# Interleaving pick transposes and spread matmuls per half on the tensor engine in the dense/spread phase, with a smaller share of destination rows gathered by DMA

A Trainium2 kernel in raw Bass, reviewed for correctness before it was run.

## The reference

~~~python
import numpy as np
import jax
import jax.numpy as jnp
def _softmax(x, axis=-1):
    return jax.nn.softmax(x, axis=axis)
def _gelu(x):
    return jax.nn.gelu(x, approximate=True)
def _silu(x):
    return jax.nn.silu(x)
def _sigmoid(x):
    return jax.nn.sigmoid(x)
def _layernorm(x, axis=-1, eps=1e-05):
    m = jnp.mean(x, axis=axis, keepdims=True)
    v = jnp.var(x, axis=axis, keepdims=True)
    return (x - m) / jnp.sqrt(v + eps)
def _scatter_add(tgt, idx, src, axis=0):
    return tgt.at[idx].add(src)
def _segment_sum(src, seg, n):
    return jax.ops.segment_sum(src, seg, n)
kernel_name = 'mk_gnn_preln_d2_gnn_r64_7dc5a7'
def setup_inputs(seed: int=0):
    np.random.seed(seed)
    _w = jnp.asarray
    def _rec_inputs():
        import jax
        import jax.numpy as jnp
        _gk = jax.random.key(seed)
        x = -0.0009044 + 1 * jax.random.normal(jax.random.fold_in(_gk, 1), (100000, 32), jnp.float32)
        src = jax.random.randint(jax.random.fold_in(_gk, 2), (50000,), 0, 100000, jnp.int32)
        dst = jax.random.randint(jax.random.fold_in(_gk, 3), (50000,), 0, 100000, jnp.int32)
        _o = jnp.argsort(dst, stable=True)
        src = src[_o]
        dst = dst[_o]
        edge_attr_32 = 0.000196303 + 1.00016 * jax.random.normal(jax.random.fold_in(_gk, 12), (50000, 32), jnp.float32)
        return (x, src, dst, edge_attr_32)
    x, src, dst, edge_attr_32 = _rec_inputs()
    def _L0_gnn_setup():
        import jax, jax.numpy as jnp
        import numpy as np
        N_NODES = 50000
        N_EDGES = 12500
        X_DIM = 32
        E_DIM = 32
        HID = 64
        OUT = 32
        key = jax.random.key(seed)
        ks = jax.random.split(key, 6)
        x = jax.random.normal(ks[0], (N_NODES, X_DIM), dtype=jnp.float32)
        edge_index = jax.random.randint(ks[1], (2, N_EDGES), 0, N_NODES, dtype=jnp.int64)
        edge_attr = jax.random.normal(ks[2], (N_EDGES, E_DIM), dtype=jnp.float32)
        in_dim = 2 * X_DIM + E_DIM
        W1 = jax.random.normal(ks[3], (in_dim, HID), dtype=jnp.float32) * (1.0 / np.sqrt(in_dim))
        b1 = jnp.zeros((HID,), dtype=jnp.float32)
        W2 = jax.random.normal(ks[4], (HID, OUT), dtype=jnp.float32) * (1.0 / np.sqrt(HID))
        b2 = jnp.zeros((OUT,), dtype=jnp.float32)
        return {'x': x, 'edge_index': edge_index, 'edge_attr': edge_attr, 'W1': W1, 'b1': b1, 'W2': W2, 'b2': b2}
    _L0_gnn_all = _L0_gnn_setup()
    _L0_gnn_in = {k: v for k, v in _L0_gnn_all.items() if k in ('W1', 'b1', 'W2', 'b2')}
    del _L0_gnn_all
    def _L1_gnn_setup():
        import jax, jax.numpy as jnp
        import numpy as np
        N_NODES = 100000
        N_EDGES = 25000
        D_FEAT = 32
        key = jax.random.key(seed)
        k1, k2, k3 = jax.random.split(key, 3)
        h = jax.random.normal(k1, (N_NODES, D_FEAT), dtype=jnp.float32)
        src = jax.random.randint(k2, (N_EDGES,), 0, N_NODES, dtype=jnp.int64)
        dst = jax.random.randint(k3, (N_EDGES,), 0, N_NODES, dtype=jnp.int64)
        return {'h': h, 'src': src, 'dst': dst}
    _L1_gnn_all = _L1_gnn_setup()
    _L1_gnn_in = {k: v for k, v in _L1_gnn_all.items() if k in ()}
    del _L1_gnn_all
    return {'x': x, 'src': src, 'dst': dst, 'edge_attr_32': edge_attr_32, 'L0_gnn_W1': _L0_gnn_in['W1'], 'L0_gnn_b1': _L0_gnn_in['b1'], 'L0_gnn_W2': _L0_gnn_in['W2'], 'L0_gnn_b2': _L0_gnn_in['b2']}
def reference(x, src, dst, edge_attr_32, L0_gnn_W1, L0_gnn_b1, L0_gnn_W2, L0_gnn_b2):
    import jax
    import jax.numpy as jnp
    def _L0_gnn_ref(x, edge_index, edge_attr, W1, b1, W2, b2):
        import jax, jax.numpy as jnp
        import numpy as np
        N_NODES = 50000
        N_EDGES = 12500
        X_DIM = 32
        E_DIM = 32
        HID = 64
        OUT = 32
        num_nodes = x.shape[0]
        rol, col = (edge_index[0], edge_index[1])
        e_feat = jnp.concatenate([x[rol], x[col], edge_attr], axis=-1)
        h = jax.nn.relu(e_feat @ W1 + b1)
        v = h @ W2 + b2
        x_cand = jax.ops.segment_max(v, col, num_segments=num_nodes)
        return jnp.maximum(x_cand, x[:, -v.shape[-1]:])
    def _L1_gnn_ref(h, src, dst):
        import jax, jax.numpy as jnp
        import numpy as np
        N_NODES = 100000
        N_EDGES = 25000
        D_FEAT = 32
        n = h.shape[0]
        msg_sum = jax.ops.segment_sum(h[src], dst, num_segments=n)
        deg = jax.ops.segment_sum(jnp.ones_like(dst, dtype=h.dtype), dst, num_segments=n)
        h_N = msg_sum / jnp.maximum(deg, 1.0)[:, None]
        return h_N
    edge_index = jnp.stack([src, dst])
    h = jnp.maximum(_layernorm(x, axis=-1), 0.0)
    x = x + _L0_gnn_ref(h, edge_index, edge_attr_32, L0_gnn_W1, L0_gnn_b1, L0_gnn_W2, L0_gnn_b2)
    h = jnp.maximum(_layernorm(x, axis=-1), 0.0)
    x = x + _L1_gnn_ref(h, src, dst)
    return x
_drawn_inputs = setup_inputs
def setup_inputs(seed=0):
    import zlib
    import numpy as np
    out = dict(_drawn_inputs(seed))
    spreads = {'L0_gnn_b1': (0.0, 0.505), 'L0_gnn_b2': (0.0, 0.293)}
    factors = {}
    for name, (base, spread) in spreads.items():
        noise = np.random.default_rng([zlib.crc32(name.encode()), seed]).standard_normal(out[name].shape)
        drawn = base * np.exp(spread * noise) if base else spread * noise
        out[name] = jnp.asarray(drawn.astype(out[name].dtype))
    for name, factor in factors.items():
        out[name] = (out[name] * factor).astype(out[name].dtype)
    return out
~~~

## The kernel before

This version passed the check below.

Parts that the change does not touch are left out, as marked.

~~~python
from contextlib import ExitStack
import concourse.bass as bass
from concourse import mybir
F32 = mybir.dt.float32
BF16 = mybir.dt.bfloat16
I32 = mybir.dt.int32
ALU = mybir.AluOpType
ACT = mybir.ActivationFunctionType
AX_X = mybir.AxisListType.X
P = 128
EPS = 1e-05
BIG = 3.0e38
OUTSIDE = 1 << 17
RE = 512
NB = 8
BE = NB * P
TILE = 2 * P
SHIFT = 8
HALF = 4
SLOTS = 2
def first(i):
    return isinstance(i, int) and i == 0
def used(eng, signal, count):
    if not first(count):
        eng.wait_ge(signal, count)
def gnn_kernel(nc, x, src, dst, edge_attr, W1, b1, W2, b2, out):
    N, D = x.shape
    E = src.shape[0]
    IN, HID = W1.shape
    G = 2 * -(-E // BE)
    FULL = E // RE
    TAIL = E - FULL * RE
    C = G * RE // P
    CR = RE // P
    J = C // NB
    NT = -(-N // TILE)
    W = HALF - 1
    LASTP = (N - (NT - 1) * TILE) // 2
    LT = NT - 1 - (J - 1) * NB
    STEPS = 2 * J * NB
    M = STEPS // NB
    SJ = -(-STEPS // P)
    NX = (J - 1) // 4
    FK = (E - (J - 1) * BE) // P
    RK = E - (J - 1) * BE - FK * P
    TURNS = (J + 1) // 2
    JD = 30
    J0 = J - JD
    MA = -(-(J0 * NB + NT - 1) // NB)
    GT = (J + JD + 1) // 2
    NXD = JD // 2
    assert J % 2 == 1 and J == 4 * NX + 1 and G == FULL + 1 and 1 < TAIL < RE and G <= P
    assert TILE == 1 << SHIFT and N < OUTSIDE - TILE and NT <= C and J * NB >= NT and 0 < LASTP < P
    assert JD % 2 == 0 and J0 % 2 == 1 and J < MA <= M and NX < GT - 1 and NXD < TURNS - 1
    assert STEPS >= C + NT - 1 and E <= (C - 1) * P and 0 < RK < P and D == 32
    masks = nc.dram_tensor("segment_masks", (G, RE), F32, kind="Internal").ap()
    ends_dram = nc.dram_tensor("chunk_ends", (G, CR), F32, kind="Internal").ap()
    steps_dram = nc.dram_tensor("merge_steps", (2, SJ * P), I32, kind="Internal").ap()
    x2 = nc.dram_tensor("x_after_layer_0", (N, D), F32, kind="Internal").ap()
    xends = nc.dram_tensor("x_at_ends", (J + JD, P, NB, D), F32, kind="Internal").ap()
    with ExitStack() as ctx:
        def sb(name, shape, dt=F32):
            return ctx.enter_context(nc.sbuf_tensor(name, shape, dt))
        def sem(name):
            return ctx.enter_context(nc.semaphore(name))
        def sems(name, n=SLOTS):
            return [sem(f"{name}{u}") for u in range(n)]
        nodes = sb("nodes", [P, (C + W) * 2 * (D + 1)])
        edges = sb("edges", [P, C + W, D + 1])
        xn = nodes[:, 0:C * 2 * D].rearrange("p (t h d) -> p t h d", h=2, d=D)
        acc = nodes[:, :].rearrange("p (t h d) -> p t h d", h=2, d=D + 1)
        ident = sb("ident", [P, P])
        ident_bf = sb("ident_bf", [P, P], BF16)
        node_of = sb("node_of", [P, TILE], BF16)
        tile_base = sb("tile_base", [P, C])
        w1_sb = sb("w1_sb", [IN, 3 * HID])
        w2_sb = sb("w2_sb", [2 * HID, 2 * D])
        b1_sb = sb("b1_sb", [2 * HID, 1])
        b2_sb = sb("b2_sb", [P, D])
        eps_sb = sb("eps_sb", [P, 1])
        zero = sb("zero", [P, 1])
        ends_idx = sb("ends_idx", [P, C + JD * NB], I32)
        src_idx = ends_idx[:, 0:C]
        last_idx = sb("last_idx", [P, C], I32)
        dst_col = sb("dst_col", [P, C])
        SLOT_T, PREV, TILES, CHUNKS, SLOT_C, WORDS = 0, NB, NB + 4, 2 * NB + 4, 3 * NB + 4, 4 * NB + 4
        steps = sb("steps", [1, M, WORDS], I32)
        zero_bf = sb("zero_bf", [D, HALF * 2 * (D + 1)], BF16)
        flat = edges[:, :, :].rearrange("p c d -> p (c d)")
        def piece(k, dt=F32):
            v = flat[0:G, k * RE:(k + 1) * RE]
            return v if dt == F32 else v.bitcast(dt)
        src_rows, dst_rows, prev_rows, next_rows = (piece(k, I32) for k in range(4))
        same_prev, penalty, same_next, src_f, dst_f, last_f = (piece(k) for k in range(4, 10))
# ... lines 95 to 116 left out
        o += 2 * SJ
        assert o <= C * (D + 1)
        idx_now = sb("idx_now", [P, SLOTS, NB], I32)
        xs = sb("xs", [P, SLOTS, NB, D])
        row_now = xs
        last_now = sb("last_now", [P, SLOTS, NB], I32)
        pick = sb("pick", [P, 2, HALF, 2, P])
        shared = [sb(f"shared{k}", [P, BE]) for k in range(3)]
        pick_bf = shared[2][:, :].bitcast(BF16).rearrange("p (f q h n) -> p f q h n", f=2, q=HALF, h=2)
        R2 = 2 * NB
        dc = shared[0][:, 0:R2 * D].rearrange("p (r d) -> p r d", d=D)
# ... lines 128 to 136 left out
        pen_sb = shared[2][0:2 * D, 0:BE // 2]
        picks_flat = pick[:, :, :, :, :].rearrange("p f q h n -> p (f q h n)")
        maxT = picks_flat[0:2 * D, 0:BE // 2]
        tmp = picks_flat[:, BE:BE + NB * D].rearrange("p (k d) -> p k d", d=D)
# ... lines 141 to 146 left out
        banks = [ctx.enter_context(nc.psum_tensor(f"banks{k}", [P, BE], F32)) for k in range(3)]
        edge_bank = ctx.enter_context(nc.psum_tensor("edge_bank", [P, RE], F32))
        featT_ps, hidT_ps, msgT_ps = banks[0][0:IN, :], banks[1][0:2 * HID, 0:RE], banks[2][0:2 * D, 0:RE]
        pickT_ps = [banks[0][:, f * RE:(f + 1) * RE].bitcast(BF16) for f in range(2)]
        xdst_ps = [banks[1][:, f * RE:f * RE + HALF * D].rearrange("p (q d) -> p q d", d=D) for f in range(2)]
        sum_ps = [banks[2][:, f * RE:f * RE + HALF * 2 * (D + 1)].rearrange("p (q h d) -> p q h d", q=HALF, h=2)
                  for f in range(2)]
        edge_ps = edge_bank[:, 0:NB * D].rearrange("p (k h d) -> p k h d", h=2, d=D)
# ... lines 155 to 165 left out
        x_in = sem("x_in")
        pick_ready, pickT_ready, pickT_copied, spread = (sems(n) for n in (
            "pick_ready", "pickT_ready", "pickT_copied", "spread"))
        added = sems("added")
        d_summed, d_centred, d_squared, d_var, d_std, d_recip, d_h, d_ready = (sem(n) for n in (
            "d_summed", "d_centred", "d_squared", "d_var", "d_std", "d_recip", "d_h", "d_ready"))
        dense_stored = sem("dense_stored")
        xd_in = sem("xd_in")
# ... lines 174 to 188 left out
        x2n_in, deg_ready, rdeg_ready, mean_ready, final_ready, out_stored = (
            sems("x2n_in"), sem("deg_ready"), sem("rdeg_ready"), sem("mean_ready"), sems("final_ready"),
            sems("out_stored"))
        pool_held, pe_held, sp_held = sem("pool_held"), sem("pe_held"), sem("sp_held")
        block = ctx.enter_context(nc.Block())
        def pairs(eng, turn, turns=TURNS):
# ... lines 195 to 202 left out
        attr = edge_attr[0:(J - 1) * BE, :].rearrange("(j k p) d -> j p k d", p=P, k=NB)
        def copy_nodes(eng, dram, dram4, tiles, j, done, load):
            def move(s, d):
                (eng.dma_start(s, d) if load else eng.dma_start(d, s)).then_inc(done, 16)
            if isinstance(j, int) and j == J - 1:
                move(tiles[:, 0:LT], dram[n0:n1, :].rearrange("(t p h) d -> p t h d", p=P, h=2))
                move(tiles[0:LASTP, LT], dram[n1:N, :].rearrange("(p h) d -> p h d", h=2))
            else:
                move(tiles, dram4[j])
        def rows(v):
            return v.rearrange("(g e) -> g e", e=RE)
        def one(v):
            return v.rearrange("(g e) -> g e", g=1)
        def step_words(eng, i, at, n, top=C - 1):
            row = steps[0:1, :, :].rearrange("a m w -> a (m w)")
            row = row[:, i * WORDS + at:i * WORDS + at + n] if isinstance(i, int) else row[:, bass.ds(i * WORDS + at, n)]
            _, v = nc.values_load_multi_w_load_instructions(
                row, engines=(eng.engine,), min_val=0, max_val=top,
# ... lines 221 to 223 left out
        def _(sp):
# ... lines 225 to 258 left out
            sp.wait_ge(masks_out, 16)
            sp.wait_ge(spread[0], MA)
            sp.wait_ge(spread[1], MA)
            sp.wait_ge(added[1], MA + 1)
            sp.wait_ge(xs_stored[0], 16 * GT)
            sp.wait_ge(xs_stored[1], 16 * (GT - 1))
# ... lines 265 to 288 left out
            def load_xdst(n):
                used(sp, xd_in, 16 * n)
                sp.sem_inc(sp_held, 1)
                sp.dma_start(edges[:, (J0 + n) * NB:(J0 + n + 1) * NB, 0:D] if isinstance(n, int)
                             else edges[:, bass.ds((n + J0) * NB, NB), 0:D], xends[n + J]).then_inc(xd_in, 16)
            def load_turn(i):
                for u in range(SLOTS):
# ... lines 296 to 318 left out
        def _(pool):
# ... lines 320 to 332 left out
            def gathers(table, indices, copied, landed, free, turns):
                pool.tensor_copy(idx_now[:, 0, :], indices[:, 0:NB]).then_inc(copied[0], 1)
                def turn(i, n):
                    for u in range(n):
# ... lines 337 to 339 left out
                        for k in range(NB):
# ... lines 341 to 348 left out
                            pool.indirect_dma_start(
                                xs[:, u, k, :], None, table,
                                bass.IndirectOffsetOnAxis(ap=idx_now[:, u, k:k + 1], axis=0)).then_inc(landed[u], 16)
                pairs(pool, turn, turns)
            pool.wait_ge(ready, 1)
# ... lines 354 to 372 left out
        def _(dve):
            chain = [0]
            def link(ins):
                chain[0] += 1
                ins.then_inc(prep, 1)
                dve.wait_ge(prep, chain[0])
            dve.memset(w1_sb[:, :], 0.0).then_inc(weights_zero, 1)
# ... lines 380 to 383 left out
            dve.memset(eps_sb[:, :], EPS).then_inc(prep, 1)
            dve.memset(xn[:, NT - 1:C], 0.0).then_inc(x_pad, 1)
            chain[0] += 1
            dve.wait_ge(lists_in, 9 * 16)
# ... lines 388 to 400 left out
            dve.wait_ge(ident_ready, 1)
            dve.tensor_copy(ident_bf[:, :], ident[:, :]).then_inc(ident_bf_ready, 1)
            dve.tensor_copy(node_of[:, :], node_i)
            dve.tensor_copy(tile_base[:, :], base_i)
# ... lines 405 to 424 left out
            def halves(at, n):
                return steps[0:1, :, at:at + n].rearrange("a m (f q) -> a m f q", q=HALF)
            for at, to, first_at, lag in ((TILES, SLOT_T, PREV, 1), (CHUNKS, SLOT_C, PREV + 2, 2)):
                for f in range(2):
                    v = halves(at, NB)[:, :, f, :]
                    dve.tensor_tensor(halves(to, NB)[:, :, f, :], v, v[:, :, 0:1].to_broadcast([1, M, HALF]),
                                      ALU.subtract)
                    dve.tensor_copy(steps[0:1, lag:M, first_at + f:first_at + f + 1], v[:, 0:M - lag, 0:1]
# ... lines 433 to 435 left out
            dve.wait_ge(idx_ready, 3)
            def step_picks(f, picks, tiles, chunks, done):
                for q in range(HALF):
                    n = f * HALF + q
                    ins = dve.tensor_scalar(picks[:, f, q].rearrange("p h n -> p (h n)"), node_of[:, :],
                                            tile_base[:, bass.ds(tiles[n], 1)], dst_col[:, bass.ds(chunks[n], 1)],
                                            ALU.add, ALU.is_equal)
                ins.then_inc(done[f], 1)
            def add(t, f, where, sums, sums_ready, target, totals):
                dve.wait_ge(sums_ready[f], t)
                dve.wait_ge(totals[1 - f], t)
                dve.tensor_tensor(target(where), target(where), sums[f], ALU.add).then_inc(totals[f], 1)
            def plain(i):
                X = (xn[:, i * NB:(i + 1) * NB] if isinstance(i, int) else xn[:, bass.ds(i * NB, NB)]
                     ).rearrange("p t h d -> p (t h) d")
                S, V, T, R = (dstat[:, n, :] for n in range(4))
                Sb, Rb = (t.unsqueeze(2).to_broadcast([P, R2, D]) for t in (S, R))
                def part(k):
                    if k == 0:
                        dve.wait_ge(x_in, 16 * (i + 1) + (16 if isinstance(i, int) and i == J - 1 else 0))
                        dve.tensor_reduce(S, X, AX_X, ALU.add).then_inc(d_summed, 1)
                    elif k == 1:
                        dve.wait_ge(d_summed, i + 1)
                        dve.scalar_tensor_tensor(dc, Sb, -1.0 / D, X, ALU.mult, ALU.add).then_inc(d_centred, 1)
                    elif k == 2:
                        dve.wait_ge(d_squared, i + 1)
                        dve.tensor_reduce(V, dq, AX_X, ALU.add).then_inc(d_var, 1)
                    else:
                        dve.wait_ge(d_std, i + 1)
                        dve.reciprocal(R, T).then_inc(d_recip, 1)
                        dve.wait_ge(d_recip, i + 1)
                        used(dve, dense_stored, 16 * i)
                        dve.scalar_tensor_tensor(dy[0], dc, 0.0, Rb, ALU.max, ALU.mult).then_inc(d_h, 1)
                        dve.wait_ge(d_h, i + 1)
                        dve.tensor_tensor(dy[0], dy[0], X, ALU.add).then_inc(d_ready, 1)
                return part
            def at_chunk(a):
                return edges[:, bass.ds(a, HALF), 0:D]
            def spread_turn(i, dense):
                v = step_words(dve, i, PREV + 2, 2 + 2 * NB)
                for f in range(2):
                    used(dve, pickT_ready[f], i)
                    step_picks(f, pick_bf, v[2:2 + NB], v[2 + NB:], pick_ready)
                part = plain(i) if dense else None
                if dense:
                    part(0)
                    part(1)
                if not isinstance(i, int) or i >= 2:
                    for f in range(2):
                        add(i - 1, f, v[f], xdst_ps, spread, at_chunk, added)
                if dense:
                    part(2)
                    part(3)
            dve.sem_inc(added[1], 1)
            spread_turn(0, True)
            spread_turn(1, True)
            with dve.Fori(2, J - 1) as i:
                spread_turn(i, True)
            spread_turn(J - 1, True)
            with dve.Fori(J, MA) as i:
                spread_turn(i, False)
            for t in (MA - 1, MA):
                where = step_words(dve, t - 1, CHUNKS, NB)[::HALF]
                for f in range(2):
                    add(t, f, where[f], xdst_ps, spread, at_chunk, added)
            dve.wait_ge(added[1], MA + 1)
            dve.wait_ge(d_ready, J)
            dve.wait_ge(dense_stored, 16 * (J + 1))
            dve.wait_ge(weights_in, 96)
            dve.wait_ge(spread[1], MA)
            dve.memset(acc[:, C:C + W], 0.0)
            dve.memset(carry[:, :], 0.0).then_inc(carried, 1)
# ... lines 508 to 519 left out
            def node_values(i, u):
# ... lines 521 to 528 left out
                dve.tensor_tensor(tmp, tmp, feats[u][:, :, D:2 * D], ALU.max).then_inc(cand_ready, 1)
                used(dve, x2_scattered[u], 16 * NB * i)
                dve.wait_ge(cand_ready, b + 1)
                if isinstance(b, int):
                    xd, li = edges[:, b * NB:(b + 1) * NB, 0:D], last_idx[:, b * NB:(b + 1) * NB]
                else:
                    xd, li = edges[:, bass.ds(b * NB, NB), 0:D], last_idx[:, bass.ds(b * NB, NB)]
                dve.tensor_tensor(row_now[:, u], tmp, xd, ALU.add)
                dve.tensor_copy(last_now[:, u, :], li).then_inc(x2_staged[u], 1)
            def layer0(i, u):
                j = i * SLOTS + u
                XD = edges[:, j * NB:(j + 1) * NB, 0:D] if isinstance(j, int) else edges[:, bass.ds(j * NB, NB), 0:D]
                S, V, T, R = (st[:, n] for n in range(4))
# ... lines 542 to 548 left out
                dve.scalar_tensor_tensor(cen[:, 1], Sb[:, 1], -1.0 / D, XD, ALU.mult, ALU.add).then_inc(centred_d, 1)
                dve.tensor_copy((acc[:, j * NB:(j + 1) * NB] if isinstance(j, int) else acc[:, bass.ds(j * NB, NB)]
                                 ).rearrange("p t h d -> p (t h d)"),
                                zero[:, 0:1].to_broadcast([P, R2 * (D + 1)])).then_inc(acc_zero, 1)
                dve.wait_ge(squared, j + 1)
                dve.tensor_reduce(V, sq[:, :, :, :], AX_X, ALU.add).then_inc(var_ready, 1)
                if not first(i):
                    scan(j - SLOTS)
                dve.wait_ge(std_ready, j + 1)
                dve.reciprocal(R, T).then_inc(recip_ready, 1)
                if not first(i):
                    node_values(i - 1, u)
                dve.wait_ge(recip_ready, j + 1)
                for s in range(2):
                    ins = dve.scalar_tensor_tensor(feats[u][:, :, s * D:(s + 1) * D], cen[:, s], 0.0, Rb[:, s],
                                                   ALU.max, ALU.mult)
                ins.then_inc(feats_ready, 1)
            dve.wait_ge(xs_stored[0], 16 * GT)
            dve.wait_ge(xs_stored[1], 16 * (GT - 1))
            for i in range(2):
                for u in range(SLOTS):
                    layer0(i, u)
            with dve.Fori(2, J0 // 2) as i:
                for u in range(SLOTS):
                    layer0(i, u)
            with dve.Fori(J0 // 2, TURNS - 1) as i:
                dve.wait_ge(xd_in, (i * 2 + 2 - J0) * 16)
                for u in range(SLOTS):
                    layer0(i, u)
            dve.wait_ge(xd_in, 16 * JD)
            layer0(TURNS - 1, 0)
            scan(J - 2)
            node_values(TURNS - 2, 1)
            scan(J - 1)
            node_values(TURNS - 1, 0)
            dve.wait_ge(acc_zero, J)
            def at_tile(b):
                return acc[:, bass.ds(b, HALF)].rearrange("p t h d -> p (t h d)")
            flat_sums = [s.rearrange("p q h d -> p (q h d)") for s in sum_ps]
            def sum_turn(i):
                v = step_words(dve, i, PREV, 4 + 2 * NB)
                for f in range(2):
                    if not first(i):
                        add(i, f, v[f], flat_sums, sum_ready, at_tile, added2)
                    step_picks(f, pick, v[4:4 + NB], v[4 + NB:], pick2_ready)
            def layer1(i, u):
                j = i * SLOTS + u
                X = xs[:, u]
                H = edges[:, j * NB:(j + 1) * NB, 0:D] if isinstance(j, int) else edges[:, bass.ds(j * NB, NB), 0:D]
                S, V, T, R = (st2[:, n, :] for n in range(4))
                Sb, Rb = (t.unsqueeze(2).to_broadcast([P, NB, D]) for t in (S, R))
                dve.wait_ge(gathered2[u], 16 * NB * (i + 1))
                dve.tensor_reduce(S, X, AX_X, ALU.add).then_inc(summed2, 1)
                dve.wait_ge(summed2, j + 1)
                dve.scalar_tensor_tensor(cen2, Sb, -1.0 / D, X, ALU.mult, ALU.add).then_inc(centred2, 1)
                dve.wait_ge(squared2, j + 1)
                dve.tensor_reduce(V, sq2, AX_X, ALU.add).then_inc(var2, 1)
                dve.wait_ge(std2, j + 1)
                dve.reciprocal(R, T).then_inc(recip2, 1)
                dve.wait_ge(recip2, j + 1)
                dve.scalar_tensor_tensor(H, cen2, 0.0, Rb, ALU.max, ALU.mult).then_inc(h2_ready, 1)
                sum_turn(j)
            dve.sem_inc(added2[1], 1)
            pairs(dve, lambda i, n: [layer1(i, u) for u in range(n)])
            sum_turn(J)
            assert M == 2 * J and (J + J) * NB >= (J - 1) * NB + NB + C - 1
            def result(i, u, last):
                j = i * SLOTS + u
                A = (acc[:, j * NB:(j + 1) * NB] if isinstance(j, int) else acc[:, bass.ds(j * NB, NB)]
                     ).rearrange("p t h d -> p (t h) d")
                deg, rdeg = dstat[:, 0, :], dstat[:, 1, :]
                dve.tensor_scalar(deg.unsqueeze(2), A[:, :, D:D + 1], 1.0, None, ALU.max).then_inc(deg_ready, 1)
                dve.wait_ge(deg_ready, j + 1)
                dve.reciprocal(rdeg, deg).then_inc(rdeg_ready, 1)
                dve.wait_ge(rdeg_ready, j + 1)
                used(dve, out_stored[u], 16 * i)
                dve.tensor_tensor(dy[u], A[:, :, 0:D], rdeg.unsqueeze(2).to_broadcast([P, R2, D]), ALU.mult
                                  ).then_inc(mean_ready, 1)
                dve.wait_ge(mean_ready, j + 1)
                dve.wait_ge(x2n_in[u], 16 * (i + 1) + (16 if last else 0))
                dve.tensor_tensor(dy[u], dy[u], x2n[u], ALU.add).then_inc(final_ready[u], 1)
            def finish(i, n):
                for u in range(n):
                    if n == SLOTS:
                        sum_turn(i * SLOTS + (J + 1 + u))
                    else:
                        where = step_words(dve, M - 1, TILES, NB)[::HALF]
                        for f in range(2):
                            add(M, f, where[f], flat_sums, sum_ready, at_tile, added2)
                    dve.wait_ge(added2[1], i * SLOTS + (J + u + 2))
                    result(i, u, n == 1)
            pairs(dve, finish)
        @block.scalar
        def _(act):
            act.wait_ge(weights_zero, 2)
            act.dma_start(w1_sb[:, HID:2 * HID], W1).then_inc(weights_in, 16)
            for h in range(2):
                act.dma_start(w2_sb[h * HID:(h + 1) * HID, h * D:(h + 1) * D], W2).then_inc(weights_in, 16)
                act.dma_start(b1_sb[h * HID:(h + 1) * HID, :], b1.rearrange("(d a) -> d a", a=1)).then_inc(weights_in, 16)
            act.dma_start(b2_sb[:, :], b2.partition_broadcast(P)).then_inc(weights_in, 16)
            act.wait_ge(ends_ready, 1)
            act.dma_start(ends_dram, ends).then_inc(ends_out, 16)
            act.wait_ge(ends_out, 16)
            act.dma_start(ends_all, ends_dram.rearrange("g k -> (g k)").partition_broadcast(P)).then_inc(ends_in, 16)
            act.wait_ge(masks_ready, 1)
            act.dma_start(masks, penalty).then_inc(masks_out, 16)
            act.wait_ge(steps_ready, 2)
            with nc.allow_non_contiguous_dma(reason="a table of 1,792 words"):
                for w in range(2):
                    act.dma_start(steps_dram[w].rearrange("(j p) -> p j", p=P), ab_i[:, w, :]).then_inc(steps_out, 16)
            act.wait_ge(steps_out, 32)
            for w in range(2):
                at = TILES if w == 0 else CHUNKS
                act.dma_start(steps[0:1, :, at:at + NB],
                              steps_dram[w:w + 1, 0:STEPS].rearrange("a (m r) -> a m r", r=NB)).then_inc(steps_in, 16)
            act.wait_ge(weights_in, 96)
            def spread_turn(i, dense):
                if dense:
                    act.wait_ge(d_centred, i + 1)
                    act.activation(dq, dc, ACT.Square, scale=D ** -0.5).then_inc(d_squared, 1)
                    act.wait_ge(d_var, i + 1)
                    act.activation(dstat[:, 2, :], dstat[:, 1, :], ACT.Sqrt, bias=eps_sb[:, 0:1]).then_inc(d_std, 1)
                for f in range(2):
                    act.wait_ge(pickT_ready[f], i + 1)
                    used(act, spread[f], i)
                    act.activation(pick[:, f].rearrange("p q h n -> p (q h n)"), pickT_ps[f], ACT.Copy
                                   ).then_inc(pickT_copied[f], 1)
                if dense:
                    act.wait_ge(d_ready, i + 1)
                    copy_nodes(act, x2, node_2, dy[0].rearrange("p (t h) d -> p t h d", h=2), i, dense_stored, False)
            spread_turn(0, True)
            with act.Fori(1, J - 1) as i:
                spread_turn(i, True)
            spread_turn(J - 1, True)
            with act.Fori(J, MA) as i:
                spread_turn(i, False)
            def layer0(i, u):
                j = i * SLOTS + u
                act.wait_ge(centred_s, j + 1)
                act.activation(sq[:, 0], cen[:, 0], ACT.Square, scale=D ** -0.5)
                act.wait_ge(centred_d, j + 1)
                act.activation(sq[:, 1], cen[:, 1], ACT.Square, scale=D ** -0.5).then_inc(squared, 1)
                act.wait_ge(var_ready, j + 1)
                act.activation(st[:, 2], st[:, 1], ACT.Sqrt, bias=eps_sb[:, 0:1]).then_inc(std_ready, 1)
                if not first(j):
                    hidden(j - 1)
                act.wait_ge(featT_ready, j + 1)
                act.activation(featT, featT_ps, ACT.Copy).then_inc(featT_copied, 1)
            def hidden(b):
                act.wait_ge(hidden_ready, b + 1)
                used(act, msg_ready, b)
                act.activation(hidT, hidT_ps, ACT.Relu, bias=b1_sb[:, 0:1]).then_inc(hidden_copied, 1)
            pairs(act, lambda i, n: [layer0(i, u) for u in range(n)])
            hidden(J - 1)
            def layer1(i, u):
                j = i * SLOTS + u
                act.wait_ge(centred2, j + 1)
                act.activation(sq2, cen2, ACT.Square, scale=D ** -0.5).then_inc(squared2, 1)
                act.wait_ge(var2, j + 1)
                act.activation(st2[:, 2, :], st2[:, 1, :], ACT.Sqrt, bias=eps_sb[:, 0:1]).then_inc(std2, 1)
            pairs(act, lambda i, n: [layer1(i, u) for u in range(n)])
            def store(i, n):
                for u in range(n):
                    act.wait_ge(final_ready[u], i + 1)
                    copy_nodes(act, out, node_o, dy[u].rearrange("p (t h) d -> p t h d", h=2), i * SLOTS + u,
                               out_stored[u], False)
            pairs(act, store)
            act.wait_ge(out_stored[0], 16 * (TURNS + 1))
            act.wait_ge(out_stored[1], 16 * (TURNS - 1))
        @block.tensor
        def _(pe):
            pe.wait_ge(ident_ready, 1)
            pe.wait_ge(prep, 5)
            pe.wait_ge(rows_f_ready, 1)
            for n, rows_f in enumerate((src_f, dst_f, last_f)):
                if n >= 2:
                    pe.wait_ge(idx_ready, n - 1)
                for k in range(CR):
                    ins = pe.transpose(idxT_ps[n % 2][:, k, :], rows_f[:, k * P:(k + 1) * P], ident[0:G, 0:G])
                ins.then_inc(idxT_ready, 1)
            pe.wait_ge(ident_bf_ready, 1)
            pe.wait_ge(table_ready, 4)
            def transposes(i):
                for f in range(2):
                    pe.wait_ge(pick_ready[f], i + 1)
                    used(pe, pickT_copied[f], i)
                    pe.sem_inc(pe_held, 1)
                    for q in range(HALF):
                        for h in range(2):
                            n = q * 2 + h
                            ins = pe.transpose(pickT_ps[f][:, n * P:(n + 1) * P], pick_bf[:, f, q, h, :],
                                               ident_bf[:, :])
                    ins.then_inc(pickT_ready[f], 1)
            def spread_rows(t, dense):
                tiles = step_words(pe, t, TILES, NB)
                slots = step_words(pe, t, SLOT_C, NB, HALF - 1)
                if dense:
                    pe.wait_ge(d_summed, t + 1)
                for f in range(2):
                    pe.wait_ge(pickT_copied[f], t + 1)
                    if f:
                        pe.wait_ge(added[1], t + 1)
                    else:
                        used(pe, added[0], t)
                    pe.matmul(xdst_ps[f].rearrange("p q d -> p (q d)"), zero_bf[:, 0:P], zero_bf[:, 0:HALF * D],
                              start=True, stop=True)
                    for q in range(HALF):
                        for h in range(2):
                            n = f * HALF + q
                            ins = pe.matmul(xdst_ps[f][:, bass.ds(slots[n], 1), :].rearrange("p q d -> p (q d)"),
                                            pick[:, f, q, h, :],
                                            xn[:, bass.ds(tiles[f * HALF + q], 1), h, :
                                               ].rearrange("p t d -> p (t d)"),
                                            start=False, stop=True, skip_group_check=True)
                    ins.then_inc(spread[f], 1)
            def spread_turn(i, dense):
                transposes(i)
                spread_rows(i - 1, dense)
            transposes(0)
            spread_turn(1, True)
            with pe.Fori(2, J + 1) as i:
                spread_turn(i, True)
            with pe.Fori(J + 1, MA) as i:
                spread_turn(i, False)
            spread_rows(MA - 1, False)
            pe.wait_ge(weights_in, 96)
            def messages(b):
                pe.wait_ge(hidden_copied, b + 1)
                pe.matmul(msgT_ps, w2_sb[:, :], hidT, start=True, stop=True).then_inc(msg_ready, 1)
            def segmax(b):
                pe.wait_ge(scanned, b + 1)
                used(pe, cand_ready, b)
                pe.sem_inc(pe_held, 1)
                for k in range(CR):
                    ins = pe.transpose(edge_ps[:, k].rearrange("p h d -> p (h d)"), maxT[:, k * P:(k + 1) * P],
                                       ident[0:2 * D, 0:2 * D])
                ins.then_inc(segmax_ready, 1)
            def layer0(i, u):
                j = i * SLOTS + u
                pe.wait_ge(feats_ready, j + 1)
                pe.wait_ge(attr_in[u], 16 * (i + 1) + (16 if isinstance(j, int) and j == J - 1 else 0))
                used(pe, featT_copied, j)
                pe.sem_inc(pe_held, 1)
                for k in range(NB):
                    ins = pe.transpose(featT_ps[:, k * P:(k + 1) * P], feats[u][:, k, :], ident[:, :])
                ins.then_inc(featT_ready, 1)
                if not first(j):
                    messages(j - 1)
                pe.wait_ge(featT_copied, j + 1)
                pe.matmul(hidT_ps, w1_sb[:, HID:3 * HID], featT[:, 0:RE], start=True, stop=False)
                if not first(j):
                    segmax(j - 1)
                pe.matmul(hidT_ps, w1_sb[:, 0:2 * HID], featT[:, RE:BE], start=False, stop=True
                          ).then_inc(hidden_ready, 1)
            pairs(pe, lambda i, n: [layer0(i, u) for u in range(n)])
            messages(J - 1)
            segmax(J - 1)
            pe.wait_ge(cand_ready, J)
            def sum_turn(i, fresh):
                slots = step_words(pe, i, SLOT_T, NB, HALF - 1)
                chunks = step_words(pe, i, CHUNKS, NB)
                if fresh:
                    pe.wait_ge(h2_ready, i + 1)
                for f in range(2):
                    pe.wait_ge(pick2_ready[f], i + 1)
                    if f:
                        pe.wait_ge(added2[1], i + 1)
                    else:
                        used(pe, added2[0], i)
                    pe.matmul(sum_ps[f].rearrange("p q h d -> p (q h d)"), zero_bf[:, 0:P], zero_bf[:, :],
                              start=True, stop=True)
                    for q in range(HALF):
                        for h in range(2):
                            n = f * HALF + q
                            ins = pe.matmul(sum_ps[f][:, bass.ds(slots[n], 1), h, :].rearrange("p q d -> p (q d)"),
                                            pick[:, f, q, h, :],
                                            edges[:, bass.ds(chunks[f * HALF + q], 1), :].rearrange("p c d -> p (c d)"),
                                            start=False, stop=True, skip_group_check=True)
                    ins.then_inc(sum_ready[f], 1)
            sum_turn(0, True)
            with pe.Fori(1, J) as i:
                sum_turn(i, True)
            with pe.Fori(J, M) as i:
                sum_turn(i, False)
_INS = ['x', 'src', 'dst', 'edge_attr_32', 'L0_gnn_W1', 'L0_gnn_b1', 'L0_gnn_W2', 'L0_gnn_b2']
def kernel(**inputs):
    import numpy as np
    import concourse.bacc as bacc
    from concourse.bass_utils import run_bass_kernel_spmd
    nc = bacc.Bacc("TRN2", target_bir_lowering=False, num_devices=1)
    arrays, args = {}, []
    for name in _INS:
        a = np.ascontiguousarray(inputs[name])
        arrays[f"in_{name}"] = a
        args.append(nc.dram_tensor(f"in_{name}", a.shape, mybir.dt.from_np(a.dtype), kind="ExternalInput").ap())
    out = nc.dram_tensor("out", inputs["x"].shape, F32, kind="ExternalOutput").ap()
# ... lines 845 to 848 left out
~~~

## The change

The spread phase turns one-hot picks into transposed picks and multiplies them by node tiles to place `x[dst]` in the edge layout. The change splits each PE turn by half: the spread matmuls of half `f` for step `i - 1` run first, then the transposes of half `f` for step `i`, so ACT can copy one half while PE works on the other. `JD` drops from 30 to 26, so fewer batches of destination rows are gathered by DMA and four more batches come from the spread phase. An assertion in the layer-1 tail is rewritten in a shorter form.

~~~diff
--- before.py
+++ after.py
@@ -43,9 +43,9 @@
     NX = (J - 1) // 4
     FK = (E - (J - 1) * BE) // P
     RK = E - (J - 1) * BE - FK * P
     TURNS = (J + 1) // 2
-    JD = 30
+    JD = 26
     J0 = J - JD
     MA = -(-(J0 * NB + NT - 1) // NB)
     GT = (J + JD + 1) // 2
     NXD = JD // 2
@@ -610,9 +610,9 @@
                 sum_turn(j)
             dve.sem_inc(added2[1], 1)
             pairs(dve, lambda i, n: [layer1(i, u) for u in range(n)])
             sum_turn(J)
-            assert M == 2 * J and (J + J) * NB >= (J - 1) * NB + NB + C - 1
+            assert M == 2 * J and (J + 1) * NB >= NB + C - 1
             def result(i, u, last):
                 j = i * SLOTS + u
                 A = (acc[:, j * NB:(j + 1) * NB] if isinstance(j, int) else acc[:, bass.ds(j * NB, NB)]
                      ).rearrange("p t h d -> p (t h) d")
@@ -727,51 +727,50 @@
                     ins = pe.transpose(idxT_ps[n % 2][:, k, :], rows_f[:, k * P:(k + 1) * P], ident[0:G, 0:G])
                 ins.then_inc(idxT_ready, 1)
             pe.wait_ge(ident_bf_ready, 1)
             pe.wait_ge(table_ready, 4)
-            def transposes(i):
+            def transposes(i, f):
+                pe.wait_ge(pick_ready[f], i + 1)
+                used(pe, pickT_copied[f], i)
+                pe.sem_inc(pe_held, 1)
+                for q in range(HALF):
+                    for h in range(2):
+                        n = q * 2 + h
+                        ins = pe.transpose(pickT_ps[f][:, n * P:(n + 1) * P], pick_bf[:, f, q, h, :], ident_bf[:, :])
+                ins.then_inc(pickT_ready[f], 1)
+            def spread_rows(t, f, tiles, slots):
+                pe.wait_ge(pickT_copied[f], t + 1)
+                if f:
+                    pe.wait_ge(added[1], t + 1)
+                else:
+                    used(pe, added[0], t)
+                pe.matmul(xdst_ps[f].rearrange("p q d -> p (q d)"), zero_bf[:, 0:P], zero_bf[:, 0:HALF * D],
+                          start=True, stop=True)
+                for q in range(HALF):
+                    for h in range(2):
+                        n = f * HALF + q
+                        ins = pe.matmul(xdst_ps[f][:, bass.ds(slots[n], 1), :].rearrange("p q d -> p (q d)"),
+                                        pick[:, f, q, h, :],
+                                        xn[:, bass.ds(tiles[n], 1), h, :].rearrange("p t d -> p (t d)"),
+                                        start=False, stop=True, skip_group_check=True)
+                ins.then_inc(spread[f], 1)
+            def spread_turn(i, dense, last=False):
+                tiles = step_words(pe, i - 1, TILES, NB)
+                slots = step_words(pe, i - 1, SLOT_C, NB, HALF - 1)
+                if dense:
+                    pe.wait_ge(d_summed, i)
                 for f in range(2):
-                    pe.wait_ge(pick_ready[f], i + 1)
-                    used(pe, pickT_copied[f], i)
-                    pe.sem_inc(pe_held, 1)
-                    for q in range(HALF):
-                        for h in range(2):
-                            n = q * 2 + h
-                            ins = pe.transpose(pickT_ps[f][:, n * P:(n + 1) * P], pick_bf[:, f, q, h, :],
-                                               ident_bf[:, :])
-                    ins.then_inc(pickT_ready[f], 1)
-            def spread_rows(t, dense):
-                tiles = step_words(pe, t, TILES, NB)
-                slots = step_words(pe, t, SLOT_C, NB, HALF - 1)
-                if dense:
-                    pe.wait_ge(d_summed, t + 1)
-                for f in range(2):
-                    pe.wait_ge(pickT_copied[f], t + 1)
-                    if f:
-                        pe.wait_ge(added[1], t + 1)
-                    else:
-                        used(pe, added[0], t)
-                    pe.matmul(xdst_ps[f].rearrange("p q d -> p (q d)"), zero_bf[:, 0:P], zero_bf[:, 0:HALF * D],
-                              start=True, stop=True)
-                    for q in range(HALF):
-                        for h in range(2):
-                            n = f * HALF + q
-                            ins = pe.matmul(xdst_ps[f][:, bass.ds(slots[n], 1), :].rearrange("p q d -> p (q d)"),
-                                            pick[:, f, q, h, :],
-                                            xn[:, bass.ds(tiles[f * HALF + q], 1), h, :
-                                               ].rearrange("p t d -> p (t d)"),
-                                            start=False, stop=True, skip_group_check=True)
-                    ins.then_inc(spread[f], 1)
-            def spread_turn(i, dense):
-                transposes(i)
-                spread_rows(i - 1, dense)
-            transposes(0)
+                    spread_rows(i - 1, f, tiles, slots)
+                    if not last:
+                        transposes(i, f)
+            transposes(0, 0)
+            transposes(0, 1)
             spread_turn(1, True)
             with pe.Fori(2, J + 1) as i:
                 spread_turn(i, True)
             with pe.Fori(J + 1, MA) as i:
                 spread_turn(i, False)
-            spread_rows(MA - 1, False)
+            spread_turn(MA, False, last=True)
             pe.wait_ge(weights_in, 96)
             def messages(b):
                 pe.wait_ge(hidden_copied, b + 1)
                 pe.matmul(msgT_ps, w2_sb[:, :], hidT, start=True, stop=True).then_inc(msg_ready, 1)
~~~

## The check

The check is the build for the chip, then a run in the instruction-level simulator with its race detector on. The run must end, and the outputs must be finite and agree with the reference within bounds. The ways it can end:

A. it passes
B. a data race: two accesses to the same memory (SBUF, PSUM or DRAM) that nothing orders, a PSUM bank conflict among them
C. a semaphore race: a wait that different increments can meet, or an increment or clear that is not ordered with a wait and can change what the wait sees
D. deadlock or hang: instructions wait on each other for ever, whether the build finds the cycle, the simulator stops, or the run times out
E. NaN or inf turns up in an output or on the way
F. wrong values: finite, but they differ from the reference by more than the check allows
G. a read of memory that was never written or still holds another tile's data, or an access out of bounds
H. the build refuses the kernel: no space, an operand or instruction that the hardware rules do not allow, or a check of the builder such as low-precision accumulation
I. the chip stops the program with an error

## The review, before the run

**Constants.** For N = 100000 and E = 50000: C = 392, J = 49, NT = 391, M = 98, TURNS = 25. With `JD = 26`: J0 = 23, MA = ceil(574 / 8) = 72, GT = 38, NXD = 13. The asserts hold: J0 is odd, 49 < 72 <= 98, 12 < 37, 13 < 24. The rewritten assert subtracts `(J - 1) * NB` from both sides of the old one; 400 >= 399 holds.

**Coverage of the spread.** The last needed pair is tile 390 with chunk 183, step 573. MA * NB = 576 steps cover it. Partial sums for chunks from 184 up are overwritten by `load_xdst`, which follows SP's wait on `added[1]` for `MA + 1`.

**Layer 0 with the new J0.** The first loop runs i = 2..10, using batches up to 21. The second starts at i = 11 and waits for `(i * 2 + 2 - J0) * 16` = 16, which is batch 23 loaded. At i = 23 it waits for 25 loads, then `16 * JD` is 26. J + JD = 75 is odd, so slot 0 stores 38 times and slot 1 stores 37, matching `GT` and `GT - 1`. `ends_idx` shrinks from 632 to 600 columns.

**PE counts.** Transposes run for i = 0 (two calls), 1, 2..49, 50..71: 72 per half. Spread rows run for t = 0..71, the last through `spread_turn(MA, False, last=True)`. DVE makes 72 picks and 72 adds per half; ACT makes 72 copies. The waits on `spread[f]` for MA are met exactly.

**Deadlock, the main risk of reordering.** PE now needs `added` before it issues `transposes(i, f)`.
- `spread_rows(i - 1, 0)` needs `added[0] >= i - 1`. DVE makes that in its turn i, after `used(dve, pickT_ready[f], i)`, which only needs `transposes(i - 1, f)` from the previous PE turn.
- The add needs `spread[f] >= i - 1`, also from the previous PE turn.
- In a dense turn the adds precede `part(2)`, the first wait on ACT in that turn. ACT produces `d_squared` before it waits on `pickT_ready[f]`.
- ACT's copy i of half f needs `spread[f] >= i` and `pickT_ready[f] >= i + 1`; PE supplies them in that order.
- For half 1, `added[1] >= t + 1` is met by the initial `sem_inc` plus t adds. At t = 0, `used` skips half 0.

No cycle remains.

**Buffers.**
- `pick_bf[:, f]`: DVE rewrites it after `pickT_ready[f] >= i`; PE reads it after `pick_ready[f] >= i + 1`.
- `pickT_ps[f]`: PE rewrites it after `pickT_copied[f] >= i`.
- `pick[:, f]`: ACT rewrites it after `spread[f] >= i`; PE reads it after `pickT_copied[f] >= t + 1`.
- `xdst_ps[f]`: PE rewrites it after the matching add.
- `xn`: PE's `d_summed >= i` still covers batch i - 1, and tiles in step t lie in batch t or earlier.

**PSUM.** The halves sit at `f * RE` fp32 columns, so each half of `banks[0]` and `banks[1]` is its own 2 KiB bank. The Trainium skill (PSUM — Partial Sum Buffer) says a transpose of 2-byte elements clears the written-bits of its bank. Here the transposes write `banks[0]` and the accumulation is in `banks[1]`, so putting them between halves disturbs no sum. Each zeroing matmul with `start=True` still directly precedes its own accumulating matmuls.

**Hand-over to layer 0.** Feature transposes reuse `banks[0]` after `feats_ready`. DVE reaches it after `spread[1] >= MA`, and PE passed both final `pickT_copied` waits before that.

**Registers and bounds.** Of the sixteen loaded words, the eight of half 1 stay live across the transposes of half 0, which use no loaded words; DVE holds up to twenty in `sum_turn`. `step_words(pe, i - 1, ...)` reads rows 0..71.

**Numerics.** All sums remain fp32, and the one-hot product gives the same rows as the gather.

**Least trust.** The elided SP and Pool loops built from `NXD`, `GT` and `J0` deserve it. The visible asserts keep their parity and order requirements.

Chances: A 90%, B 3%, C 1%, D 3%, E 0.5%, F 1%, G 0.5%, H 1%, I 0%.
Forecast: A

## The result

The version passed the check.

## Which parts matter

Each of these was run through the same check:

- the change without its part at lines 47 to 47 (from `JD = 30`) of the kernel before: passed the check
- the change without its part at lines 614 to 614 (from `assert M == 2 * J and (J + J) * NB >= (J - 1) * NB + NB + C - 1`) of the kernel before: passed the check

## Why

The version passed. It also passed with `JD = 30` restored and with the old assertion restored. The reordered tensor-engine turn was present in all three runs, so it held at both values of `JD`. `JD = 26` with the old turn order is not run.

**No cycle in the new order.** In turn i, PE first runs `spread_rows(i - 1, f, tiles, slots)` and then `transposes(i, f)`.
- The rows of half 0 wait for `added[0]` to reach i - 1. DVE makes that add in its turn i, after both `used(dve, pickT_ready[f], i)` waits.
- Those waits need only `transposes(i - 1, f)`, which PE issued one turn earlier. The add itself waits for `spread[0]` at i - 1, also from PE's previous turn.
- Half 1 waits for `added[1]` at i. `dve.sem_inc(added[1], 1)` gives the first count, and i - 1 adds give the rest.
- ACT's copy of step i needs `pickT_ready[f]` at i + 1 and `spread[f]` at i. PE makes both in turn i. Before that, ACT needs `d_var`, which DVE makes after adds that depend only on PE's previous turn.

**The ends of the pipeline.** DVE makes picks for steps 0 to 71, so `pick_ready[f]` stops at 72. `spread_turn(MA, False, last=True)` drains step 71 and skips the transposes. Without `last=True`, `transposes(72, 0)` would wait for 73. That call stands before `spread_rows(71, 1, ...)` in PE's code, so `spread[1]` would stay at 71 and DVE's `add(72, 1)` would wait for ever (not run). Dropping `transposes(0, 1)` would also hang: `spread_rows(0, 1)` waits for `pickT_copied[1]` at 1, and ACT would have nothing to copy (not run).

**New overlap in PSUM.** ACT could already copy `pickT_ps[0]` while PE accumulated into `xdst_ps[1]`, because `spread[0]` reaches i before `spread_rows(i - 1, 1)` in the old order too. In the new order that copy can also overlap PE's transposes into `pickT_ps[1]`, and ACT's copy of `pickT_ps[1]` can overlap PE's sums in `xdst_ps[0]`. The halves of `pickT_ps` lie in `banks[0]` and those of `xdst_ps` in `banks[1]`, and each half starts at `f * RE` fp32 columns, a whole 2 KiB bank. `pickT_ps[f]` is rewritten only after `used(pe, pickT_copied[f], i)`. `pick[:, f]` is rewritten by ACT only after `used(act, spread[f], i)`. `xdst_ps[f]` is zeroed only after the earlier add of that half.

**Node tiles.** Step t reads tiles up to 8t + 7, hence batch t at most. `pe.wait_ge(d_summed, i)` shows that batch i - 1 has landed, and t is i - 1. ACT's copy of step i - 1 also follows `act.wait_ge(d_centred, i + 1)` of its own turn i - 1, so PE's wait for `pickT_copied[f]` at i orders the same batch a second time.

**The smaller JD.** J0 is 23 and MA is 72. The last needed pair is tile 390 with chunk 183, step 573, and 576 steps cover it. Layer 0's second loop starts at turn 11, which uses batches 22 and 23. `dve.wait_ge(xd_in, (i * 2 + 2 - J0) * 16)` asks there for 16, one loaded batch, and that is batch 23. Starting the waited loop a turn later would use batch 23 without this wait (not run).

**The assertion.** The old form gives 784 >= 783 and the new one 400 >= 399, the same inequality less 384. It changes nothing at these sizes.

**What stays open.** The SP and Pool loops that use `NXD`, `GT` and `J0` are left out, so that the smaller `JD` suits them rests on the pass. Neither partial run takes the reordering out.

## On a chip

The runs show that the order is sound in the simulator but not that PE waits less on a chip; no timing is shown. The Trainium skill (PSUM — Partial Sum Buffer) says that two engines in one bank and quadrant at once raise an error and can corrupt data. The code keeps the newly overlapping halves in separate banks, and no chip run is shown.

## The review in hindsight

The forecast was right. The step that decided it was tracing PE's new need for `added` before `transposes(i, f)`: the review found that DVE's `pickT_ready[f]` wait before that add "only needs `transposes(i - 1, f)` from the previous PE turn", and that the add's own wait on `spread[f]` is met from the previous turn as well, so this path closes no cycle. It also counted 72 picks, transposes, copies, spread rows and adds per half, which covers the `last=True` drain where an extra transpose would hang.

The bank argument went through the 2-byte transposes clearing written-bits and closed it with `banks[0]` against `banks[1]`. It did not spell out the new overlaps, ACT's copy of half 0 with PE's transposes of half 1 and ACT's copy of half 1 with PE's sums of half 0, though the stated bank layout settles them. Its least trusted place, the left-out SP and Pool loops, caused no failure, and naming it as unseen was fair.

## What to carry to other kernels

When a software-pipelined turn is split into halves and reordered, write down for each new "before" which turn of each other engine supplies the wait; a supplier that itself waits, directly or through another engine, for something after the moved instruction closes a cycle. Then count the prologue and the drain separately, since an extra or missing stage there can leave a semaphore one short. Check that accesses which newly overlap lie in different PSUM banks. When a split constant moves, recompute the first and last loop trip of every consumer with the real numbers.
